# A change to a kernel

A Trainium2 kernel in Tile for eight cores. Each change is traced through the code before it is run; then its result is given, and at the end why.

## The inputs

From the reference program:

~~~python
kernel_name = 'mk_seq_preln_d2_jaxref_r8_7814f9'
~~~

The reference program's inputs, by name, type and shape, before any split over the cores:

~~~text
L0_attn_x: bfloat16 [8, 512, 128]
L0_attn_w: bfloat16 [384, 128]
L0_attn_w_out: bfloat16 [128, 128]
L0_ffn_router_w: bfloat16 [8, 128]
L0_ffn_w1: bfloat16 [8, 128, 512]
L0_ffn_b1: bfloat16 [8, 512]
L0_ffn_w2: bfloat16 [8, 512, 128]
L0_ffn_b2: bfloat16 [8, 128]
L1_attn_w_attn: bfloat16 [128, 144]
L1_attn_w_proj: bfloat16 [128, 128]
L1_ffn_w_freq_real: bfloat16 [128, 128]
L1_ffn_w_freq_imag: bfloat16 [128, 128]
L1_ffn_bias: bfloat16 [128]
~~~

## The kernel

This version passes the check below.

~~~python
import numpy as np
import ml_dtypes
import concourse.bass as bass
from concourse import mybir
F32 = mybir.dt.float32
BF = mybir.dt.bfloat16
ALU = mybir.AluOpType
ACT = mybir.ActivationFunctionType
AX = mybir.AxisListType
SCALE = float(1.0 / np.sqrt(8.0))
CAP = 129
ROUNDS = 3
def input_shard_spec():
    return {"L0_attn_x": (("core_a", "core_b", "hbm"), None, None)}
def _consts():
    n = 128
    i = np.arange(n)
    ident = np.eye(n)
    tri = (i[:, None] <= i[None, :]).astype(np.float64)
    ones = np.ones((n, n))
    blk = (i[:, None] // 8 == i[None, :] // 8).astype(np.float64)
    blk16 = (i[:, None] // 16 == i[None, :] // 16).astype(np.float64)
    ang = 2 * np.pi * ((i[:, None] * i[None, :]) % n) / n
    c, s = np.cos(ang), np.sin(ang)
    return np.concatenate([ident, tri, ones, blk, blk16, c, s, -s], axis=1).astype(ml_dtypes.bfloat16)
def _fconsts():
    p = np.arange(128)
    hm = ((p[:, None] // 8) % 4 == np.arange(4)[None, :]).astype(np.float32)
    kk = ((p % 16) + 1).astype(np.float32)[:, None]
    iota8 = np.broadcast_to(np.arange(8, dtype=np.float32)[None, :], (128, 8))
    selc = ((p[:, None] // 16 == np.arange(8)[None, :]) & (p[:, None] % 16 == 0)).astype(np.float32)
    mh = np.full((128, 4), -0.5, np.float32)
    return np.concatenate([hm, kk, iota8, selc, mh, np.eye(128, dtype=np.float32), np.ones((128, 128), np.float32)], axis=1).astype(np.float32)
def kernel(tc, ins, outs):
    nc = tc.nc
    out = outs[0]
    V, S, P, G = nc.vector, nc.scalar, nc.tensor, nc.gpsimd
    cdram = nc.inline_tensor(_consts(), name="cbf")
    fdram = nc.inline_tensor(_fconsts(), name="cf32")
    with tc.sbuf_pool(name="c", bufs=1) as cp, tc.sbuf_pool(name="w", bufs=2) as wp, \
            tc.psum_pool(name="ps", bufs=1) as pp:
        xb = cp.tile([128, 4, 128], BF, name="xb")
        xv = ins["L0_attn_x"][:, :, :].rearrange("b (c p) d -> p (b c) d", p=128)
        nc.sync.dma_start(out=xb[:, 0:2, :], in_=xv[:, 0:2, :])
        nc.scalar.dma_start(out=xb[:, 2:4, :], in_=xv[:, 2:4, :])
        cs = cp.tile([128, 8 * 128], BF, name="cs")
        nc.sync.dma_start(out=cs[:], in_=cdram[:, :])
        w0 = cp.tile([128, 3, 128], BF, name="w0")
        nc.scalar.dma_start(out=w0[:], in_=ins["L0_attn_w"][:, :].rearrange("(k p) d -> p k d", p=128))
        cf = cp.tile([128, 281], F32, name="cf")
        nc.sync.dma_start(out=cf[:], in_=fdram[:, :])
        wout = cp.tile([128, 128], BF, name="wout")
        nc.sync.dma_start(out=wout[:], in_=ins["L0_attn_w_out"][:, :])
        rw = cp.tile([8, 128], BF, name="rw")
        nc.sync.dma_start(out=rw[:], in_=ins["L0_ffn_router_w"][:, :])
        W1r = [cp.tile([128, 4, 512], BF, name=f"w1r{g}") for g in range(2)]
        W1b = [cp.tile([128, 4, 512], BF, name=f"w1b{g}") for g in range(2)]
        W1 = [cp.tile([128, 4, 512], BF, name=f"w1_{g}") for g in range(2)]
        W2 = [cp.tile([128, 4, 4, 128], BF, name=f"w2_{g}") for g in range(2)]
        w1d = ins["L0_ffn_w1"]
        for g in range(2):
            es = slice(4 * g, 4 * g + 4)
            nc.sync.dma_start(out=W1r[g][:], in_=w1d[es, :, :].rearrange("e d h -> d e h"))
            nc.sync.dma_start(out=W1b[g][:], in_=w1d[es, 127, :][None, :, :].to_broadcast([128, 4, 512]))
            nc.sync.dma_start(out=W1[g][127:128, :, :], in_=ins["L0_ffn_b1"][es, :][None, :, :])
        for g in range(2):
            es = slice(4 * g, 4 * g + 4)
            nc.sync.dma_start(out=W2[g][:], in_=ins["L0_ffn_w2"][es, :, :].rearrange("e (p k) d -> p e k d", k=4))
        b2 = cp.tile([8, 128], BF, name="b2")
        nc.sync.dma_start(out=b2[:], in_=ins["L0_ffn_b2"][:, :])
        wat = cp.tile([128, 144], BF, name="wat")
        nc.sync.dma_start(out=wat[:], in_=ins["L1_attn_w_attn"][:, :])
        wpr = cp.tile([128, 128], BF, name="wpr")
        nc.sync.dma_start(out=wpr[:], in_=ins["L1_attn_w_proj"][:, :])
        wfr = cp.tile([128, 2, 128], BF, name="wfr")
        nc.sync.dma_start(out=wfr[:, 0, :], in_=ins["L1_ffn_w_freq_real"][:, :])
        nc.sync.dma_start(out=wfr[:, 1, :], in_=ins["L1_ffn_w_freq_imag"][:, :])
        fb = cp.tile([1, 128], BF, name="fb")
        nc.sync.dma_start(out=fb[:], in_=ins["L1_ffn_bias"].rearrange("(o d) -> o d", o=1))
        ident, tri, ones, blk, blk16, Cc, Sc, Sn = (cs[:, 128 * i:128 * i + 128] for i in range(8))
        hm = cf[:, 0:4]
        kk = cf[:, 4:5]
        iota8 = cf[:, 5:13]
        selc = cf[:, 13:21]
        mh = cf[:, 21:25]
        idf = cf[:, 25:153]
        onesf = cf[:, 153:281]
        def mm(shape=(128, 512), dt=F32):
            return pp.tile(list(shape), dt, name="mm", tag="mm", bufs=3)
        def unit(shape=(128, 2, 4, 128)):
            return pp.tile(list(shape), F32, name="u", tag="u", bufs=2)
        def sm(shape, dt=F32, name="t", bufs=4):
            return wp.tile(list(shape), dt, name=name, tag=name, bufs=bufs)
        xn1 = cp.tile([128, 4, 128], BF, name="xn1")
        xn2 = cp.tile([128, 4, 128], BF, name="xn2")
        G.memset(xn2[:, :, 127:128], 1.0)
        xnT = cp.tile([128, 4, 128], BF, name="xnT")
        kTx = cp.tile([128, 4, 128], BF, name="kTx")
        kTm = [cp.tile([128, 4, 128], BF, name=f"kTm{i}") for i in range(4)]
        Kt = cp.tile([128, 4, 128], BF, name="Kt")
        Vt = cp.tile([128, 4, 128], BF, name="Vt")
        qsT = cp.tile([128, 4, 128], BF, name="qsT")
        x1 = cp.tile([128, 4, 128], F32, name="x1")
        x2 = cp.tile([128, 4, 128], F32, name="x2")
        xn2T = cp.tile([128, 4, 128], BF, name="xn2T")
        sc = cp.tile([128, 4, 8], F32, name="sc")
        Va = cp.tile([128, 4, 9], BF, name="Va")
        G.memset(Va[:], 1.0)
        def ln(srcs, dsts, n=128):
            k = len(srcs)
            mv = sm([128, k, 2], name=f"mv{k}")
            for i, s in enumerate(srcs):
                st = sm([128, 6], name="st")
                V.bn_stats(out=st[:], in_=s)
                V.bn_aggr(out=mv[:, i, :], in_=st[:])
            ve = sm([128, k], name=f"ve{k}")
            V.tensor_scalar(out=ve[:, :, None], in0=mv[:, :, 1:2], scalar1=1e-5, scalar2=None, op0=ALU.add)
            rs = sm([128, k], name=f"rs{k}")
            G.tensor_tensor(out=rs[:], in0=ve[:], in1=mh[:, 0:k], op=ALU.pow)
            for i, (s, d) in enumerate(zip(srcs, dsts)):
                V.tensor_scalar(out=d[:, 0:n], in0=s[:, 0:n], scalar1=mv[:, i, 0:1], scalar2=rs[:, i:i + 1], op0=ALU.subtract, op1=ALU.mult)
        def transp(srcs, dst, eng):
            t = mm((128, 4, 128), BF)
            for i, s in enumerate(srcs):
                P.transpose(t[:, i, :], s, ident)
            (S.copy if eng is S else V.tensor_copy)(out=dst, in_=t[:, 0:len(srcs), :])
        wT = cp.tile([128, 3, 128], BF, name="wT")
        transp([w0[:, k, :] for k in range(3)], wT[:], S)
        q_exp = []
        for hf in range(2):
            c2 = slice(2 * hf, 2 * hf + 2)
            cc_ = [2 * hf, 2 * hf + 1]
            ln([xb[:, c, :] for c in cc_], [xn1[:, c, :] for c in cc_])
            transp([xn1[:, c, :] for c in cc_], xnT[:, c2, :], S)
            u = unit((128, 2, 512))
            for i, c in enumerate(cc_):
                P.matmul(u[:, i, 0:384], lhsT=xnT[:, c, :], rhs=wT[:].rearrange("p a b -> p (a b)"), start=True, stop=True)
            q3 = u[:, :, 0:128].rearrange("p c (h l) -> p c h l", l=8)
            qm = sm([128, 2, 16], name="qm", bufs=2)
            V.tensor_reduce(out=qm[:], in_=q3, axis=AX.X, op=ALU.max)
            qe = sm([128, 2, 16, 8], name="qe", bufs=2)
            V.tensor_tensor(out=qe[:], in0=q3, in1=qm[:, :, :, None].to_broadcast([128, 2, 16, 8]), op=ALU.subtract)
            ke = sm([128, 2, 128], name="ke", bufs=2)
            S.activation(out=ke[:], in_=u[:, :, 128:256], func=ACT.Exp, scale=SCALE)
            G.tensor_scalar(out=Kt[:, c2, :], in0=ke[:], scalar1=1e-6, scalar2=None, op0=ALU.add)
            S.copy(out=Vt[:, c2, :], in_=u[:, :, 256:384])
            m = mm()
            P.matmul(m[:, 0:256], lhsT=wT[:, 1, :], rhs=xnT[:, c2, :].rearrange("p a b -> p (a b)"), start=True, stop=True)
            S.activation(out=kTx[:, c2, :].rearrange("p a b -> p (a b)"), in_=m[:, 0:256], func=ACT.Exp, scale=SCALE)
            S.activation(out=qe[:], in_=qe[:], func=ACT.Exp, scale=SCALE)
            for i in range(4):
                G.tensor_scalar(out=kTm[i][:, c2, :], in0=kTx[:, c2, :], scalar1=1e-6, scalar2=hm[:, i:i + 1], op0=ALU.add, op1=ALU.mult)
            qsum = sm([128, 2, 16], name="qsum", bufs=2)
            V.tensor_reduce(out=qsum[:], in_=qe[:], axis=AX.X, op=ALU.add)
            kn = mm()
            for i, c in enumerate(cc_):
                for c3 in range(c + 1):
                    P.matmul(kn[:, i * 128:(i + 1) * 128], lhsT=(tri if c3 == c else ones), rhs=Kt[:, c3, :], start=(c3 == 0), stop=(c3 == c))
            den = sm([128, 2, 16, 8], name="den", bufs=2)
            V.tensor_tensor(out=den[:], in0=kn[:, 0:256].rearrange("p (c h l) -> p c h l", c=2, l=8), in1=qsum[:, :, :, None].to_broadcast([128, 2, 16, 8]), op=ALU.mult)
            V.reciprocal(out=den[:], in_=den[:])
            qs = sm([128, 2, 128], BF, name="qs", bufs=2)
            V.tensor_tensor(out=qs[:].rearrange("p a b -> p (a b)"), in0=qe[:].rearrange("p c h l -> p (c h l)"), in1=den[:].rearrange("p c h l -> p (c h l)"), op=ALU.mult)
            transp([qs[:, i, :] for i in range(2)], qsT[:, c2, :], S)
        rwd = cp.tile([8, 128], F32, name="rwd")
        rwh = cp.tile([8, 2, 128], BF, name="rwh")
        rw127 = cp.tile([8, 1], F32, name="rw127")
        G.tensor_copy(out=rw127[:], in_=rw[:, 127:128])
        G.tensor_scalar(out=rwd[:], in0=rw[:], scalar1=rw127[:, 0:1], scalar2=None, op0=ALU.subtract)
        G.tensor_copy(out=rwh[:, 0, :], in_=rwd[:])
        G.tensor_tensor(out=rwh[:, 1, :], in0=rwd[:], in1=rwh[:, 0, :], op=ALU.subtract)
        t = mm((128, 4, 128), BF)
        rwT = cp.tile([128, 2, 8], BF, name="rwT")
        for i in range(2):
            P.transpose(t[:, i, 0:8], rwh[:, i, :], ident[0:8, 0:8])
        V.tensor_copy(out=rwT[:], in_=t[:, 0:2, 0:8])
        for e in range(8):
            G.tensor_tensor(out=W1[e // 4][0:127, e % 4, :], in0=W1r[e // 4][0:127, e % 4, :], in1=W1b[e // 4][0:127, e % 4, :], op=ALU.subtract)
        def l0_chunk(c):
            A = wp.tile([128, 4, 4, 128], BF, name="A", tag="A", bufs=3)
            for g in range(2):
                u = unit()
                for i in range(4):
                    for jj in range(2):
                        j = 2 * g + jj
                        P.matmul(u[:, jj, i, :], lhsT=kTm[i][32 * j:32 * j + 32, c, :], rhs=qsT[32 * j:32 * j + 32, c, :], start=True, stop=True)
                uf = u[:].rearrange("p j i t -> p (j i) t")
                af = A[:, 2 * g:2 * g + 2, :, :].rearrange("p j i t -> p (j i) t")
                if g == 0:
                    V.tensor_tensor(out=af, in0=uf, in1=tri[:, None, :].to_broadcast([128, 8, 128]), op=ALU.mult)
                else:
                    S.copy(out=af, in_=uf)
                    G.affine_select(out=af, in_=af, pattern=[[0, 8], [1, 128]], compare_op=ALU.is_ge, fill=0.0, base=0, channel_multiplier=-1)
            y = pp.tile([128, 512], F32, name="y", tag="y", bufs=1)
            if c > 0:
                st = mm()
                for c3 in range(c):
                    P.matmul(st[:, 0:128], lhsT=Kt[:, c3, :], rhs=Vt[:, c3, :], start=(c3 == 0), stop=(c3 == c - 1))
                Sb = sm([128, 128], BF, name="Sb", bufs=2)
                V.tensor_tensor(out=Sb[:], in0=st[:, 0:128], in1=blk, op=ALU.mult)
                P.matmul(y[:, 0:128], lhsT=qsT[:, c, :], rhs=Sb[:], start=True, stop=False)
            for h in range(16):
                P.matmul(y[:, 8 * h:8 * h + 8], lhsT=A[:, h // 4, h % 4, :], rhs=Vt[:, c, 8 * h:8 * h + 8], start=(c == 0 and h == 0), stop=(h == 15))
            yb = sm([128, 128], BF, name="yb", bufs=2)
            S.copy(out=yb[:], in_=y[:, 0:128])
            yT = sm([128, 1, 128], BF, name="yT", bufs=2)
            transp([yb[:]], yT[:], S)
            m = mm()
            P.matmul(m[:, 0:128], lhsT=yT[:, 0, :], rhs=wout[:], start=True, stop=True)
            V.tensor_tensor(out=x1[:, c, :], in0=m[:, 0:128], in1=xb[:, c, :], op=ALU.add)
        pr = cp.tile([128, 512], F32, name="pr")
        scr = cp.tile([128, 4, 8, 16], F32, name="scr")
        for hf in range(2):
            c2 = slice(2 * hf, 2 * hf + 2)
            cc_ = [2 * hf, 2 * hf + 1]
            for c in cc_:
                l0_chunk(c)
            ln([x1[:, c, :] for c in cc_], [xn2[:, c, :] for c in cc_], n=127)
            transp([xn2[:, c, :] for c in cc_], xn2T[:, c2, :], S)
            m = mm()
            for i, c in enumerate(cc_):
                for k in range(2):
                    P.matmul(m[:, 8 * i:8 * i + 8], lhsT=xn2T[:, c, :], rhs=rwT[:, k, :], start=(k == 0), stop=(k == 1))
            lg = m[:, 0:16].rearrange("p (c e) -> p c e", e=8)
            rm = sm([128, 2], name="rm")
            V.tensor_reduce(out=rm[:], in_=lg, axis=AX.X, op=ALU.max)
            z = sm([128, 2, 8], name="z")
            V.tensor_tensor(out=z[:], in0=lg, in1=rm[:, :, None].to_broadcast([128, 2, 8]), op=ALU.subtract)
            S.activation(out=z[:], in_=z[:], func=ACT.Tanh, scale=0.5)
            dn = sm([128, 2, 8], name="dn")
            V.tensor_scalar(out=dn[:], in0=z[:], scalar1=-1.0, scalar2=1.0, op0=ALU.mult, op1=ALU.add)
            V.reciprocal(out=dn[:], in_=dn[:])
            V.scalar_tensor_tensor(out=z[:], in0=z[:], scalar=1.0, in1=dn[:], op0=ALU.add, op1=ALU.mult)
            V.tensor_reduce(out=rm[:], in_=z[:], axis=AX.X, op=ALU.add)
            V.reciprocal(out=rm[:], in_=rm[:])
            V.tensor_tensor(out=sc[:, c2, :], in0=z[:], in1=rm[:, :, None].to_broadcast([128, 2, 8]), op=ALU.mult)
            V.tensor_copy(out=scr[:, c2, :, :], in_=sc[:, c2, :, None].to_broadcast([128, 2, 8, 16]))
        m = mm()
        for c in range(4):
            P.transpose(m[:, c * 128:(c + 1) * 128], scr[:, c, :, :].rearrange("p e k -> p (e k)"), idf)
        S.copy(out=pr[:], in_=m[:])
        junk = cp.tile([128, 512], F32, name="junk")
        lo = sm([128, 1], name="lo")
        V.memset(lo[:], 0.0)
        w = 1.0
        for r in range(ROUNDS):
            w = w / 17.0
            th = sm([128, 1], name="th")
            if r == 0:
                V.tensor_scalar(out=th[:], in0=kk, scalar1=w, scalar2=None, op0=ALU.mult)
            else:
                V.tensor_scalar(out=th[:], in0=kk, scalar1=w, scalar2=lo[:, 0:1], op0=ALU.mult, op1=ALU.add)
            cnt = sm([128, 1], name="cnt")
            V.tensor_scalar(out=junk[:], in0=pr[:], scalar1=th[:, 0:1], scalar2=None, op0=ALU.is_ge, op1=ALU.add, accum_out=cnt[:])
            sel = sm([128, 1], BF, name="sel")
            V.tensor_scalar(out=sel[:], in0=cnt[:], scalar1=CAP - 0.5, scalar2=None, op0=ALU.is_ge)
            n = mm()
            P.matmul(n[:, 0:1], lhsT=blk16, rhs=sel[:], start=True, stop=True)
            lo2 = sm([128, 1], name="lo")
            V.scalar_tensor_tensor(out=lo2[:], in0=n[:, 0:1], scalar=w, in1=lo[:], op0=ALU.mult, op1=ALU.add)
            lo = lo2
        hi = sm([128, 1], name="hi")
        V.tensor_scalar(out=hi[:], in0=lo[:], scalar1=w, scalar2=None, op0=ALU.add)
        cnh = sm([128, 1], name="cnt")
        V.tensor_scalar(out=junk[:], in0=pr[:], scalar1=hi[:, 0:1], scalar2=None, op0=ALU.is_ge, op1=ALU.add, accum_out=cnh[:])
        V.scalar_tensor_tensor(out=junk[:], in0=pr[:], scalar=hi[:, 0:1], in1=pr[:], op0=ALU.is_lt, op1=ALU.mult)
        m8 = sm([128, 8], name="m8")
        V.max(out=m8[:], in_=junk[:])
        av = sm([128, 7], name="av")
        V.tensor_tensor(out=av[:], in0=m8[:, 0:7], in1=m8[:, 1:8], op=ALU.add)
        oh = sm([128, 7], name="oh")
        V.tensor_scalar(out=oh[:], in0=iota8[:, 0:7], scalar1=cnh[:, 0:1], scalar2=CAP - 1.0, op0=ALU.add, op1=ALU.is_equal)
        thf = sm([128, 1], name="thf")
        oh2 = sm([128, 7], name="oh2")
        V.scalar_tensor_tensor(out=oh2[:], in0=oh[:], scalar=0.5, in1=av[:], op0=ALU.mult, op1=ALU.mult, accum_out=thf[:])
        thD = sm([128, 8], name="thD")
        V.tensor_scalar(out=thD[:], in0=selc, scalar1=thf[:, 0:1], scalar2=None, op0=ALU.mult)
        m = mm()
        P.matmul(m[:, 0:8], lhsT=onesf, rhs=thD[:], start=True, stop=True)
        gates = cp.tile([128, 4, 8], F32, name="gates")
        msk = cp.tile([128, 4, 8], F32, name="msk")
        V.tensor_tensor(out=msk[:], in0=sc[:], in1=m[:, None, 0:8].to_broadcast([128, 4, 8]), op=ALU.is_ge)
        V.tensor_tensor(out=gates[:], in0=sc[:], in1=msk[:], op=ALU.mult)
        hT = [[cp.tile([128, 4, 256], BF, name=f"hT{e}_{hf}") for hf in range(2)] for e in range(8)]
        for hf in range(2):
            xr = xn2T[:, 2 * hf:2 * hf + 2, :].rearrange("p a b -> p (a b)")
            for e in range(8):
                u = unit((128, 4, 256))
                w1e = W1[e // 4][:, e % 4, :].rearrange("d (p k) -> d k p", k=4)
                for k in range(4):
                    P.matmul(u[:, k, :], lhsT=w1e[:, k, :], rhs=xr, start=True, stop=True)
                S.activation(out=hT[e][hf][:], in_=u[:], func=ACT.Gelu)
        m = mm()
        gTb = cp.tile([8, 512], BF, name="gTb")
        for c in range(4):
            P.transpose(m[0:8, c * 128:(c + 1) * 128], gates[:, c, :], idf)
        V.tensor_copy(out=gTb[:], in_=m[0:8, :])
        def moe_out(c):
            m = mm()
            P.matmul(m[:, 0:128], lhsT=gTb[:, c * 128:(c + 1) * 128], rhs=b2[:], start=True, stop=True)
            V.tensor_tensor(out=x2[:, c, :], in0=m[:, 0:128], in1=x1[:, c, :], op=ALU.add)
            for g in range(2):
                yp = mm((128, 4, 128))
                for i in range(4):
                    e = 4 * g + i
                    for k in range(4):
                        P.matmul(yp[:, i, :], lhsT=hT[e][c // 2][:, k, (c % 2) * 128:(c % 2) * 128 + 128], rhs=W2[g][:, i, k, :], start=(k == 0), stop=(k == 3))
                for i in range(4):
                    V.scalar_tensor_tensor(out=x2[:, c, :], in0=yp[:, i, :], scalar=gates[:, c, 4 * g + i:4 * g + i + 1], in1=x2[:, c, :], op0=ALU.mult, op1=ALU.add)
        wkm = cp.tile([128, 4, 4, 4, 8], BF, name="wkm")
        G.memset(wkm[:], 0.0)
        for i in range(4):
            G.tensor_copy(out=wkm[:, i, :, i, :], in_=wat[:, None, 128:136].to_broadcast([128, 4, 8]))
        AT = cp.tile([128, 128], BF, name="AT")
        BT = cp.tile([128, 128], BF, name="BT")
        Mf = cp.tile([128, 128], BF, name="Mf")
        m = mm()
        P.matmul(m[:, 0:128], lhsT=wfr[:, 0, :], rhs=Cc, start=True, stop=False)
        P.matmul(m[:, 0:128], lhsT=wfr[:, 1, :], rhs=Sc, start=False, stop=True)
        V.tensor_scalar(out=AT[:], in0=m[:, 0:128], scalar1=1.0 / 128, scalar2=None, op0=ALU.mult)
        m = mm()
        P.matmul(m[:, 0:128], lhsT=wfr[:, 1, :], rhs=Cc, start=True, stop=False)
        P.matmul(m[:, 0:128], lhsT=wfr[:, 0, :], rhs=Sn, start=False, stop=True)
        V.tensor_scalar(out=BT[:], in0=m[:, 0:128], scalar1=1.0 / 128, scalar2=None, op0=ALU.mult)
        m = mm()
        P.matmul(m[:, 0:128], lhsT=AT[:], rhs=Cc, start=True, stop=False)
        P.matmul(m[:, 0:128], lhsT=BT[:], rhs=Sn, start=False, stop=True)
        V.tensor_copy(out=Mf[:], in_=m[:, 0:128])
        xn3 = cp.tile([128, 4, 128], BF, name="xn3")
        xn3T = cp.tile([128, 4, 128], BF, name="xn3T")
        q1T = cp.tile([128, 4, 128], BF, name="q1T")
        k1m = cp.tile([128, 4, 4, 128], BF, name="k1m")
        og = [cp.tile([128, 128], BF, name=f"og{c}") for c in range(4)]
        every = [cp.tile([128, 8, 128], BF, name=f"every{c}") for c in range(4)]
        def l1_prep(c):
            ln([x2[:, c, :]], [xn3[:, c, :]])
            transp([xn3[:, c, :]], xn3T[:, c:c + 1, :], V)
            m = mm()
            P.matmul(m[:, 0:128], lhsT=wat[:, 0:128], rhs=xn3T[:, c, :], start=True, stop=True)
            P.matmul(m[:, 128:136], lhsT=xn3T[:, c, :], rhs=wat[:, 136:144], start=True, stop=True)
            V.tensor_copy(out=q1T[:, c, :], in_=m[:, 0:128])
            V.tensor_copy(out=Va[:, c, 0:8], in_=m[:, 128:136])
            m = mm((128, 4, 128))
            for i in range(4):
                P.matmul(m[:, i, :], lhsT=wkm[:, i, :, :, :].rearrange("p a b c -> p (a b c)"), rhs=xn3T[:, c, :], start=True, stop=True)
            V.tensor_copy(out=k1m[:, c, :, :], in_=m[:])
        def l1_attn(c):
            y = pp.tile([128, 512], F32, name="y", tag="y", bufs=1)
            for sb in range(c + 1):
                Pt = wp.tile([128, 4, 4, 128], BF, name="Pt", tag="A", bufs=3)
                for g in range(2):
                    u = unit()
                    for i in range(4):
                        for jj in range(2):
                            j = 2 * g + jj
                            P.matmul(u[:, jj, i, :], lhsT=k1m[32 * j:32 * j + 32, sb, i, :], rhs=q1T[32 * j:32 * j + 32, c, :], start=True, stop=True)
                    pf = Pt[:, 2 * g:2 * g + 2, :, :].rearrange("p j i t -> p (j i) t")
                    S.activation(out=pf, in_=u[:].rearrange("p j i t -> p (j i) t"), func=ACT.Exp, scale=SCALE)
                    if sb == c:
                        if g == 0:
                            G.affine_select(out=pf, in_=pf, pattern=[[0, 8], [1, 128]], compare_op=ALU.is_ge, fill=0.0, base=0, channel_multiplier=-1)
                        else:
                            V.tensor_tensor(out=pf, in0=pf, in1=tri[:, None, :].to_broadcast([128, 8, 128]), op=ALU.mult)
                for h in range(16):
                    P.matmul(y[:, 9 * h:9 * h + 9], lhsT=Pt[:, h // 4, h % 4, :], rhs=Va[:, sb, :], start=(sb == 0 and h == 0), stop=(sb == c and h == 15), skip_group_check=True)
            return y
        def l1_tail(c, y):
            y9 = y[:, 0:144].rearrange("p (h n) -> p h n", n=9)
            rd = sm([128, 16], name="rd")
            V.reciprocal(out=rd[:, :, None], in_=y9[:, :, 8:9])
            yb = sm([128, 128], BF, name="yb", bufs=2)
            V.tensor_tensor(out=yb[:].rearrange("p (h l) -> p h l", l=8), in0=y9[:, :, 0:8], in1=rd[:, :, None].to_broadcast([128, 16, 8]), op=ALU.mult)
            yT = sm([128, 1, 128], BF, name="yT", bufs=2)
            transp([yb[:]], yT[:], V)
            m = mm()
            P.matmul(m[:, 0:128], lhsT=yT[:, 0, :], rhs=wpr[:], start=True, stop=True)
            x3 = sm([128, 128], name="x3", bufs=2)
            V.tensor_tensor(out=x3[:], in0=m[:, 0:128], in1=x2[:, c, :], op=ALU.add)
            xn = sm([128, 128], BF, name="xn4", bufs=2)
            ln([x3[:]], [xn[:]])
            xnT4 = sm([128, 1, 128], BF, name="xnT4", bufs=2)
            transp([xn[:]], xnT4[:], V)
            m = mm()
            P.matmul(m[:, 0:128], lhsT=xnT4[:, 0, :], rhs=Mf[:], start=True, stop=False)
            P.matmul(m[:, 0:128], lhsT=ones[0:1, :], rhs=fb[:], start=False, stop=True)
            V.tensor_tensor(out=og[c][:], in0=m[:, 0:128], in1=x3[:], op=ALU.add)
        ov = out[:, :, :].rearrange("b (c p) d -> c p b d", p=128)
        with tc.collective(replica_groups=[list(range(8))], shared_outs=[t[:] for t in every], sems=4) as cc:
            for c in range(4):
                moe_out(c)
                l1_prep(c)
            for c in range(4):
                y = l1_attn(c)
                l1_tail(c, y)
                cc.remote_dma_broadcast_einops(every[c][:], og[c][:], remote_sem=cc.sems[c], repeat="R p f -> S p R f")
                cc.wait_inc(cc.sems[c], 16, acquire=[every[c][:]])
                nc.sync.dma_start(out=ov[c, :, 0:4, :], in_=every[c][:, 0:4, :])
                nc.sync.dma_start(out=ov[c, :, 4:8, :], in_=every[c][:, 4:8, :])
~~~

## The check

Each version is built for the chip and then run in the instruction-level simulator with its race detector on. The run must end, and the outputs must be finite and agree with the reference within bounds. A version can fail by a data race, a semaphore race, a deadlock, NaN or inf, wrong values, a read of memory that it has not written, or a refusal by the build. The simulator fills memory that was never written with NaN and refuses most reads of bytes that still belong to an earlier tile. Tile gives a tile its slot at its first write; tiles of one tag take their slots in the order in which the code first writes them, while other ready work may be reordered; a deadlock over slots is found when the kernel is built.

## Change 1, to the kernel above

~~~diff
--- before.py
+++ after.py
@@ -22,15 +22,18 @@
     blk16 = (i[:, None] // 16 == i[None, :] // 16).astype(np.float64)
     ang = 2 * np.pi * ((i[:, None] * i[None, :]) % n) / n
     c, s = np.cos(ang), np.sin(ang)
-    return np.concatenate([ident, tri, ones, blk, blk16, c, s, -s], axis=1).astype(ml_dtypes.bfloat16)
+    tri64 = np.zeros((n, n))
+    tri64[:, :64] = (i[:, None] % 64 <= np.arange(64)[None, :])
+    cen = np.eye(n) - 1.0 / n
+    return np.concatenate([ident, tri, ones, blk, blk16, c, s, -s, tri64, cen], axis=1).astype(ml_dtypes.bfloat16)
 def _fconsts():
     p = np.arange(128)
     hm = ((p[:, None] // 8) % 4 == np.arange(4)[None, :]).astype(np.float32)
     kk = ((p % 16) + 1).astype(np.float32)[:, None]
-    iota8 = np.broadcast_to(np.arange(8, dtype=np.float32)[None, :], (128, 8))
+    iota9 = np.broadcast_to(np.arange(-1, 8, dtype=np.float32)[None, :], (128, 9))
     selc = ((p[:, None] // 16 == np.arange(8)[None, :]) & (p[:, None] % 16 == 0)).astype(np.float32)
     mh = np.full((128, 4), -0.5, np.float32)
-    return np.concatenate([hm, kk, iota8, selc, mh, np.eye(128, dtype=np.float32), np.ones((128, 128), np.float32)], axis=1).astype(np.float32)
+    return np.concatenate([hm, kk, selc, mh, np.eye(128, dtype=np.float32), np.ones((128, 128), np.float32), iota9], axis=1).astype(np.float32)
 def kernel(tc, ins, outs):
     nc = tc.nc
     out = outs[0]
@@ -43,11 +46,11 @@
         xv = ins["L0_attn_x"][:, :, :].rearrange("b (c p) d -> p (b c) d", p=128)
         nc.sync.dma_start(out=xb[:, 0:2, :], in_=xv[:, 0:2, :])
         nc.scalar.dma_start(out=xb[:, 2:4, :], in_=xv[:, 2:4, :])
-        cs = cp.tile([128, 8 * 128], BF, name="cs")
+        cs = cp.tile([128, 10 * 128], BF, name="cs")
         nc.sync.dma_start(out=cs[:], in_=cdram[:, :])
         w0 = cp.tile([128, 3, 128], BF, name="w0")
         nc.scalar.dma_start(out=w0[:], in_=ins["L0_attn_w"][:, :].rearrange("(k p) d -> p k d", p=128))
-        cf = cp.tile([128, 281], F32, name="cf")
+        cf = cp.tile([128, 282], F32, name="cf")
         nc.sync.dma_start(out=cf[:], in_=fdram[:, :])
         wout = cp.tile([128, 128], BF, name="wout")
         nc.sync.dma_start(out=wout[:], in_=ins["L0_attn_w_out"][:, :])
@@ -75,16 +78,17 @@
         wfr = cp.tile([128, 2, 128], BF, name="wfr")
         nc.sync.dma_start(out=wfr[:, 0, :], in_=ins["L1_ffn_w_freq_real"][:, :])
         nc.sync.dma_start(out=wfr[:, 1, :], in_=ins["L1_ffn_w_freq_imag"][:, :])
-        fb = cp.tile([1, 128], BF, name="fb")
-        nc.sync.dma_start(out=fb[:], in_=ins["L1_ffn_bias"].rearrange("(o d) -> o d", o=1))
-        ident, tri, ones, blk, blk16, Cc, Sc, Sn = (cs[:, 128 * i:128 * i + 128] for i in range(8))
+        fb = cp.tile([128, 128], BF, name="fb")
+        nc.sync.dma_start(out=fb[:], in_=ins["L1_ffn_bias"].rearrange("(o d) -> o d", o=1).to_broadcast([128, 128]))
+        ident, tri, ones, blk, blk16, Cc, Sc, Sn, tri64, cen = (cs[:, 128 * i:128 * i + 128] for i in range(10))
+        tri64 = tri64[:, 0:64]
         hm = cf[:, 0:4]
         kk = cf[:, 4:5]
-        iota8 = cf[:, 5:13]
-        selc = cf[:, 13:21]
-        mh = cf[:, 21:25]
-        idf = cf[:, 25:153]
-        onesf = cf[:, 153:281]
+        selc = cf[:, 5:13]
+        mh = cf[:, 13:17]
+        idf = cf[:, 17:145]
+        onesf = cf[:, 145:273]
+        iota9 = cf[:, 273:282]
         def mm(shape=(128, 512), dt=F32):
             return pp.tile(list(shape), dt, name="mm", tag="mm", bufs=3)
         def unit(shape=(128, 2, 4, 128)):
@@ -117,8 +121,9 @@
             V.tensor_scalar(out=ve[:, :, None], in0=mv[:, :, 1:2], scalar1=1e-5, scalar2=None, op0=ALU.add)
             rs = sm([128, k], name=f"rs{k}")
             G.tensor_tensor(out=rs[:], in0=ve[:], in1=mh[:, 0:k], op=ALU.pow)
-            for i, (s, d) in enumerate(zip(srcs, dsts)):
+            for i, (s, d) in enumerate(zip(srcs, dsts or [])):
                 V.tensor_scalar(out=d[:, 0:n], in0=s[:, 0:n], scalar1=mv[:, i, 0:1], scalar2=rs[:, i:i + 1], op0=ALU.subtract, op1=ALU.mult)
+            return mv, ve, rs
         def transp(srcs, dst, eng):
             t = mm((128, 4, 128), BF)
             for i, s in enumerate(srcs):
@@ -126,7 +131,7 @@
             (S.copy if eng is S else V.tensor_copy)(out=dst, in_=t[:, 0:len(srcs), :])
         wT = cp.tile([128, 3, 128], BF, name="wT")
         transp([w0[:, k, :] for k in range(3)], wT[:], S)
-        q_exp = []
+        rq = cp.tile([128, 4, 16], F32, name="rq")
         for hf in range(2):
             c2 = slice(2 * hf, 2 * hf + 2)
             cc_ = [2 * hf, 2 * hf + 1]
@@ -140,28 +145,29 @@
             V.tensor_reduce(out=qm[:], in_=q3, axis=AX.X, op=ALU.max)
             qe = sm([128, 2, 16, 8], name="qe", bufs=2)
             V.tensor_tensor(out=qe[:], in0=q3, in1=qm[:, :, :, None].to_broadcast([128, 2, 16, 8]), op=ALU.subtract)
-            ke = sm([128, 2, 128], name="ke", bufs=2)
-            S.activation(out=ke[:], in_=u[:, :, 128:256], func=ACT.Exp, scale=SCALE)
-            G.tensor_scalar(out=Kt[:, c2, :], in0=ke[:], scalar1=1e-6, scalar2=None, op0=ALU.add)
-            S.copy(out=Vt[:, c2, :], in_=u[:, :, 256:384])
             m = mm()
             P.matmul(m[:, 0:256], lhsT=wT[:, 1, :], rhs=xnT[:, c2, :].rearrange("p a b -> p (a b)"), start=True, stop=True)
             S.activation(out=kTx[:, c2, :].rearrange("p a b -> p (a b)"), in_=m[:, 0:256], func=ACT.Exp, scale=SCALE)
+            ke = sm([128, 2, 128], BF, name="ke", bufs=2)
+            S.activation(out=ke[:], in_=u[:, :, 128:256], func=ACT.Exp, scale=SCALE)
+            V.tensor_scalar(out=Kt[:, c2, :], in0=ke[:], scalar1=1e-6, scalar2=None, op0=ALU.add)
             S.activation(out=qe[:], in_=qe[:], func=ACT.Exp, scale=SCALE)
-            for i in range(4):
-                G.tensor_scalar(out=kTm[i][:, c2, :], in0=kTx[:, c2, :], scalar1=1e-6, scalar2=hm[:, i:i + 1], op0=ALU.add, op1=ALU.mult)
-            qsum = sm([128, 2, 16], name="qsum", bufs=2)
-            V.tensor_reduce(out=qsum[:], in_=qe[:], axis=AX.X, op=ALU.add)
+            S.copy(out=Vt[:, c2, :], in_=u[:, :, 256:384])
             kn = mm()
             for i, c in enumerate(cc_):
                 for c3 in range(c + 1):
                     P.matmul(kn[:, i * 128:(i + 1) * 128], lhsT=(tri if c3 == c else ones), rhs=Kt[:, c3, :], start=(c3 == 0), stop=(c3 == c))
-            den = sm([128, 2, 16, 8], name="den", bufs=2)
-            V.tensor_tensor(out=den[:], in0=kn[:, 0:256].rearrange("p (c h l) -> p c h l", c=2, l=8), in1=qsum[:, :, :, None].to_broadcast([128, 2, 16, 8]), op=ALU.mult)
-            V.reciprocal(out=den[:], in_=den[:])
+            lk = sm([128, 256], name="lk", bufs=2)
+            S.activation(out=lk[:], in_=kn[:, 0:256], func=ACT.Ln)
+            S.activation(out=lk[:], in_=lk[:], func=ACT.Exp, scale=-1.0)
+            for i in range(4):
+                V.tensor_scalar(out=kTm[i][:, c2, :], in0=kTx[:, c2, :], scalar1=1e-6, scalar2=hm[:, i:i + 1], op0=ALU.add, op1=ALU.mult)
             qs = sm([128, 2, 128], BF, name="qs", bufs=2)
-            V.tensor_tensor(out=qs[:].rearrange("p a b -> p (a b)"), in0=qe[:].rearrange("p c h l -> p (c h l)"), in1=den[:].rearrange("p c h l -> p (c h l)"), op=ALU.mult)
+            V.tensor_tensor(out=qs[:].rearrange("p a b -> p (a b)"), in0=qe[:].rearrange("p c h l -> p (c h l)"), in1=lk[:], op=ALU.mult)
             transp([qs[:, i, :] for i in range(2)], qsT[:, c2, :], S)
+            qsum = sm([128, 2, 16], name="qsum", bufs=2)
+            V.tensor_reduce(out=qsum[:], in_=qe[:], axis=AX.X, op=ALU.add)
+            V.reciprocal(out=rq[:, c2, :], in_=qsum[:])
         rwd = cp.tile([8, 128], F32, name="rwd")
         rwh = cp.tile([8, 2, 128], BF, name="rwh")
         rw127 = cp.tile([8, 1], F32, name="rw127")
@@ -177,32 +183,29 @@
         for e in range(8):
             G.tensor_tensor(out=W1[e // 4][0:127, e % 4, :], in0=W1r[e // 4][0:127, e % 4, :], in1=W1b[e // 4][0:127, e % 4, :], op=ALU.subtract)
         def l0_chunk(c):
-            A = wp.tile([128, 4, 4, 128], BF, name="A", tag="A", bufs=3)
-            for g in range(2):
-                u = unit()
-                for i in range(4):
-                    for jj in range(2):
-                        j = 2 * g + jj
-                        P.matmul(u[:, jj, i, :], lhsT=kTm[i][32 * j:32 * j + 32, c, :], rhs=qsT[32 * j:32 * j + 32, c, :], start=True, stop=True)
-                uf = u[:].rearrange("p j i t -> p (j i) t")
-                af = A[:, 2 * g:2 * g + 2, :, :].rearrange("p j i t -> p (j i) t")
-                if g == 0:
-                    V.tensor_tensor(out=af, in0=uf, in1=tri[:, None, :].to_broadcast([128, 8, 128]), op=ALU.mult)
-                else:
-                    S.copy(out=af, in_=uf)
-                    G.affine_select(out=af, in_=af, pattern=[[0, 8], [1, 128]], compare_op=ALU.is_ge, fill=0.0, base=0, channel_multiplier=-1)
+            A = wp.tile([128, 16, 64], BF, name="A", tag="A", bufs=3)
+            u = unit((128, 16, 64))
+            for i in range(4):
+                for a in range(2):
+                    for j in range(4):
+                        P.matmul(u[64 * a:64 * a + 64, 4 * j + i, :], lhsT=kTm[i][32 * j:32 * j + 32, c, 64 * a:64 * a + 64], rhs=qsT[32 * j:32 * j + 32, c, 64 * a:64 * a + 64], start=True, stop=True)
+            V.tensor_tensor(out=A[:], in0=u[:], in1=tri64[:, None, :].to_broadcast([128, 16, 64]), op=ALU.mult)
             y = pp.tile([128, 512], F32, name="y", tag="y", bufs=1)
-            if c > 0:
-                st = mm()
-                for c3 in range(c):
-                    P.matmul(st[:, 0:128], lhsT=Kt[:, c3, :], rhs=Vt[:, c3, :], start=(c3 == 0), stop=(c3 == c - 1))
-                Sb = sm([128, 128], BF, name="Sb", bufs=2)
-                V.tensor_tensor(out=Sb[:], in0=st[:, 0:128], in1=blk, op=ALU.mult)
-                P.matmul(y[:, 0:128], lhsT=qsT[:, c, :], rhs=Sb[:], start=True, stop=False)
-            for h in range(16):
-                P.matmul(y[:, 8 * h:8 * h + 8], lhsT=A[:, h // 4, h % 4, :], rhs=Vt[:, c, 8 * h:8 * h + 8], start=(c == 0 and h == 0), stop=(h == 15))
+            st = mm()
+            for a in range(2):
+                parts = [(c3, 128) for c3 in range(c)] + ([(c, 64)] if a else [])
+                for n, (c3, kr) in enumerate(parts):
+                    P.matmul(st[:, a * 128:a * 128 + 128], lhsT=Kt[0:kr, c3, :], rhs=Vt[0:kr, c3, :], start=(n == 0), stop=(n == len(parts) - 1))
+            Sb = sm([128, 2, 128], BF, name="Sb", bufs=2)
+            a0 = 1 if c == 0 else 0
+            V.tensor_tensor(out=Sb[:, a0:, :], in0=st[:, a0 * 128:256].rearrange("p (a m) -> p a m", m=128), in1=blk[:, None, :].to_broadcast([128, 2 - a0, 128]), op=ALU.mult)
+            for a in range(2):
+                if a >= a0:
+                    P.matmul(y[64 * a:64 * a + 64, 0:128], lhsT=qsT[:, c, 64 * a:64 * a + 64], rhs=Sb[:, a, :], start=True, stop=False)
+                for h in range(16):
+                    P.matmul(y[64 * a:64 * a + 64, 8 * h:8 * h + 8], lhsT=A[64 * a:64 * a + 64, h, :], rhs=Vt[64 * a:64 * a + 64, c, 8 * h:8 * h + 8], start=(a < a0 and h == 0), stop=(h == 15))
             yb = sm([128, 128], BF, name="yb", bufs=2)
-            S.copy(out=yb[:], in_=y[:, 0:128])
+            V.tensor_tensor(out=yb[:].rearrange("p (h l) -> p h l", l=8), in0=y[:, 0:128].rearrange("p (h l) -> p h l", l=8), in1=rq[:, c, :, None].to_broadcast([128, 16, 8]), op=ALU.mult)
             yT = sm([128, 1, 128], BF, name="yT", bufs=2)
             transp([yb[:]], yT[:], S)
             m = mm()
@@ -235,52 +238,64 @@
             V.reciprocal(out=rm[:], in_=rm[:])
             V.tensor_tensor(out=sc[:, c2, :], in0=z[:], in1=rm[:, :, None].to_broadcast([128, 2, 8]), op=ALU.mult)
             V.tensor_copy(out=scr[:, c2, :, :], in_=sc[:, c2, :, None].to_broadcast([128, 2, 8, 16]))
-        m = mm()
+        pT = mm()
         for c in range(4):
-            P.transpose(m[:, c * 128:(c + 1) * 128], scr[:, c, :, :].rearrange("p e k -> p (e k)"), idf)
-        S.copy(out=pr[:], in_=m[:])
+            P.transpose(pT[:, c * 128:(c + 1) * 128], scr[:, c, :, :].rearrange("p e k -> p (e k)"), idf)
+        S.copy(out=pr[:], in_=pT[:])
         junk = cp.tile([128, 512], F32, name="junk")
-        lo = sm([128, 1], name="lo")
-        V.memset(lo[:], 0.0)
-        w = 1.0
+        junk2 = cp.tile([128, 512], F32, name="junk2")
+        w = 1.0 / 17.0
+        lo = None
+        th = sm([128, 1], name="th")
+        V.tensor_scalar(out=th[:], in0=kk, scalar1=w, scalar2=None, op0=ALU.mult)
         for r in range(ROUNDS):
-            w = w / 17.0
-            th = sm([128, 1], name="th")
-            if r == 0:
-                V.tensor_scalar(out=th[:], in0=kk, scalar1=w, scalar2=None, op0=ALU.mult)
-            else:
-                V.tensor_scalar(out=th[:], in0=kk, scalar1=w, scalar2=lo[:, 0:1], op0=ALU.mult, op1=ALU.add)
+            w2 = w / 17.0
             cnt = sm([128, 1], name="cnt")
-            V.tensor_scalar(out=junk[:], in0=pr[:], scalar1=th[:, 0:1], scalar2=None, op0=ALU.is_ge, op1=ALU.add, accum_out=cnt[:])
+            V.tensor_scalar(out=junk[:], in0=pT[:], scalar1=th[:, 0:1], scalar2=None, op0=ALU.is_ge, op1=ALU.add, accum_out=cnt[:])
             sel = sm([128, 1], BF, name="sel")
             V.tensor_scalar(out=sel[:], in0=cnt[:], scalar1=CAP - 0.5, scalar2=None, op0=ALU.is_ge)
             n = mm()
             P.matmul(n[:, 0:1], lhsT=blk16, rhs=sel[:], start=True, stop=True)
+            base = sm([128, 1], name="base")
+            last = r == ROUNDS - 1
+            if lo is None:
+                V.tensor_scalar(out=base[:], in0=kk, scalar1=w2, scalar2=None, op0=ALU.mult)
+            elif last:
+                V.tensor_scalar(out=base[:], in0=lo[:], scalar1=w, scalar2=None, op0=ALU.add)
+            else:
+                V.tensor_scalar(out=base[:], in0=kk, scalar1=w2, scalar2=lo[:, 0:1], op0=ALU.mult, op1=ALU.add)
+            th = sm([128, 1], name="th")
+            V.scalar_tensor_tensor(out=th[:], in0=n[:, 0:1], scalar=w, in1=base[:], op0=ALU.mult, op1=ALU.add)
             lo2 = sm([128, 1], name="lo")
-            V.scalar_tensor_tensor(out=lo2[:], in0=n[:, 0:1], scalar=w, in1=lo[:], op0=ALU.mult, op1=ALU.add)
+            if lo is None:
+                V.tensor_scalar(out=lo2[:], in0=n[:, 0:1], scalar1=w, scalar2=None, op0=ALU.mult)
+            elif not last:
+                V.scalar_tensor_tensor(out=lo2[:], in0=n[:, 0:1], scalar=w, in1=lo[:], op0=ALU.mult, op1=ALU.add)
             lo = lo2
-        hi = sm([128, 1], name="hi")
-        V.tensor_scalar(out=hi[:], in0=lo[:], scalar1=w, scalar2=None, op0=ALU.add)
+            w = w2
+        hi = th
         cnh = sm([128, 1], name="cnt")
-        V.tensor_scalar(out=junk[:], in0=pr[:], scalar1=hi[:, 0:1], scalar2=None, op0=ALU.is_ge, op1=ALU.add, accum_out=cnh[:])
-        V.scalar_tensor_tensor(out=junk[:], in0=pr[:], scalar=hi[:, 0:1], in1=pr[:], op0=ALU.is_lt, op1=ALU.mult)
+        V.scalar_tensor_tensor(out=junk[:], in0=pT[:], scalar=hi[:, 0:1], in1=pr[:], op0=ALU.is_lt, op1=ALU.mult)
+        V.tensor_scalar(out=junk2[:], in0=pT[:], scalar1=hi[:, 0:1], scalar2=None, op0=ALU.is_ge, op1=ALU.add, accum_out=cnh[:])
         m8 = sm([128, 8], name="m8")
         V.max(out=m8[:], in_=junk[:])
-        av = sm([128, 7], name="av")
-        V.tensor_tensor(out=av[:], in0=m8[:, 0:7], in1=m8[:, 1:8], op=ALU.add)
-        oh = sm([128, 7], name="oh")
-        V.tensor_scalar(out=oh[:], in0=iota8[:, 0:7], scalar1=cnh[:, 0:1], scalar2=CAP - 1.0, op0=ALU.add, op1=ALU.is_equal)
+        oh9 = sm([128, 9], name="oh9")
+        G.tensor_scalar(out=oh9[:], in0=iota9, scalar1=cnh[:, 0:1], scalar2=CAP - 1.0, op0=ALU.add, op1=ALU.is_equal)
+        oh = sm([128, 8], name="oh")
+        G.tensor_tensor(out=oh[:], in0=oh9[:, 0:8], in1=oh9[:, 1:9], op=ALU.add)
         thf = sm([128, 1], name="thf")
-        oh2 = sm([128, 7], name="oh2")
-        V.scalar_tensor_tensor(out=oh2[:], in0=oh[:], scalar=0.5, in1=av[:], op0=ALU.mult, op1=ALU.mult, accum_out=thf[:])
+        oh2 = sm([128, 8], name="oh2")
+        V.scalar_tensor_tensor(out=oh2[:], in0=oh[:], scalar=0.5, in1=m8[:], op0=ALU.mult, op1=ALU.mult, accum_out=thf[:])
         thD = sm([128, 8], name="thD")
         V.tensor_scalar(out=thD[:], in0=selc, scalar1=thf[:, 0:1], scalar2=None, op0=ALU.mult)
         m = mm()
         P.matmul(m[:, 0:8], lhsT=onesf, rhs=thD[:], start=True, stop=True)
         gates = cp.tile([128, 4, 8], F32, name="gates")
+        gatb = cp.tile([128, 4, 8], BF, name="gatb")
         msk = cp.tile([128, 4, 8], F32, name="msk")
         V.tensor_tensor(out=msk[:], in0=sc[:], in1=m[:, None, 0:8].to_broadcast([128, 4, 8]), op=ALU.is_ge)
         V.tensor_tensor(out=gates[:], in0=sc[:], in1=msk[:], op=ALU.mult)
+        G.tensor_copy(out=gatb[:], in_=gates[:])
         hT = [[cp.tile([128, 4, 256], BF, name=f"hT{e}_{hf}") for hf in range(2)] for e in range(8)]
         for hf in range(2):
             xr = xn2T[:, 2 * hf:2 * hf + 2, :].rearrange("p a b -> p (a b)")
@@ -290,23 +305,26 @@
                 for k in range(4):
                     P.matmul(u[:, k, :], lhsT=w1e[:, k, :], rhs=xr, start=True, stop=True)
                 S.activation(out=hT[e][hf][:], in_=u[:], func=ACT.Gelu)
-        m = mm()
-        gTb = cp.tile([8, 512], BF, name="gTb")
-        for c in range(4):
-            P.transpose(m[0:8, c * 128:(c + 1) * 128], gates[:, c, :], idf)
-        V.tensor_copy(out=gTb[:], in_=m[0:8, :])
-        def moe_out(c):
-            m = mm()
-            P.matmul(m[:, 0:128], lhsT=gTb[:, c * 128:(c + 1) * 128], rhs=b2[:], start=True, stop=True)
+        gTb = cp.tile([8, 4, 128], BF, name="gTb")
+        def moe_mm(c):
+            u = unit((128, 8, 128))
+            for e in range(8):
+                for k in range(4):
+                    P.matmul(u[:, e, :], lhsT=hT[e][c // 2][:, k, (c % 2) * 128:(c % 2) * 128 + 128], rhs=W2[e // 4][:, e % 4, k, :], start=(k == 0), stop=(k == 3))
+            return u
+        def moe_out(c, u):
+            tb = sm([128, 8, 128], BF, name="tb", bufs=2)
+            V.tensor_tensor(out=tb[:, 0:5, :], in0=u[:, 0:5, :], in1=gates[:, c, 0:5, None].to_broadcast([128, 5, 128]), op=ALU.mult)
+            for e in range(5, 8):
+                S.activation(out=tb[:, e, :], in_=u[:, e, :], func=ACT.Copy, scale=gates[:, c, e:e + 1])
+            m = mm((128, 128), BF)
+            P.transpose(m[0:8, :], gatb[:, c, :], ident)
+            V.tensor_copy(out=gTb[:, c, :], in_=m[0:8, :])
+            m = mm()
+            for e in range(8):
+                P.matmul(m[:, 0:128], lhsT=ident, rhs=tb[:, e, :], start=(e == 0), stop=False)
+            P.matmul(m[:, 0:128], lhsT=gTb[:, c, :], rhs=b2[:], start=False, stop=True)
             V.tensor_tensor(out=x2[:, c, :], in0=m[:, 0:128], in1=x1[:, c, :], op=ALU.add)
-            for g in range(2):
-                yp = mm((128, 4, 128))
-                for i in range(4):
-                    e = 4 * g + i
-                    for k in range(4):
-                        P.matmul(yp[:, i, :], lhsT=hT[e][c // 2][:, k, (c % 2) * 128:(c % 2) * 128 + 128], rhs=W2[g][:, i, k, :], start=(k == 0), stop=(k == 3))
-                for i in range(4):
-                    V.scalar_tensor_tensor(out=x2[:, c, :], in0=yp[:, i, :], scalar=gates[:, c, 4 * g + i:4 * g + i + 1], in1=x2[:, c, :], op0=ALU.mult, op1=ALU.add)
         wkm = cp.tile([128, 4, 4, 4, 8], BF, name="wkm")
         G.memset(wkm[:], 0.0)
         for i in range(4):
@@ -326,24 +344,43 @@
         P.matmul(m[:, 0:128], lhsT=AT[:], rhs=Cc, start=True, stop=False)
         P.matmul(m[:, 0:128], lhsT=BT[:], rhs=Sn, start=False, stop=True)
         V.tensor_copy(out=Mf[:], in_=m[:, 0:128])
+        Mc = cp.tile([128, 128], BF, name="Mc")
+        m = mm()
+        P.matmul(m[:, 0:128], lhsT=cen, rhs=Mf[:], start=True, stop=True)
+        V.tensor_copy(out=Mc[:], in_=m[:, 0:128])
+        wpT = cp.tile([128, 1, 128], BF, name="wpT")
+        transp([wpr[:]], wpT[:], V)
+        WP = cp.tile([128, 2, 128], BF, name="WP")
+        G.tensor_copy(out=WP[:, 0, :], in_=wpr[:])
+        m = mm()
+        P.matmul(m[:, 0:128], lhsT=wpT[:, 0, :], rhs=Mc[:], start=True, stop=True)
+        V.tensor_copy(out=WP[:, 1, :], in_=m[:, 0:128])
         xn3 = cp.tile([128, 4, 128], BF, name="xn3")
         xn3T = cp.tile([128, 4, 128], BF, name="xn3T")
         q1T = cp.tile([128, 4, 128], BF, name="q1T")
         k1m = cp.tile([128, 4, 4, 128], BF, name="k1m")
         og = [cp.tile([128, 128], BF, name=f"og{c}") for c in range(4)]
         every = [cp.tile([128, 8, 128], BF, name=f"every{c}") for c in range(4)]
+        x2b = cp.tile([128, 4, 128], F32, name="x2b")
+        xM = cp.tile([128, 4, 128], F32, name="xM")
         def l1_prep(c):
-            ln([x2[:, c, :]], [xn3[:, c, :]])
+            mv, ve, rs = ln([x2[:, c, :]], [xn3[:, c, :]])
             transp([xn3[:, c, :]], xn3T[:, c:c + 1, :], V)
             m = mm()
             P.matmul(m[:, 0:128], lhsT=wat[:, 0:128], rhs=xn3T[:, c, :], start=True, stop=True)
             P.matmul(m[:, 128:136], lhsT=xn3T[:, c, :], rhs=wat[:, 136:144], start=True, stop=True)
             V.tensor_copy(out=q1T[:, c, :], in_=m[:, 0:128])
+            m2 = mm((128, 4, 128))
+            for i in range(4):
+                P.matmul(m2[:, i, :], lhsT=wkm[:, i, :, :, :].rearrange("p a b c -> p (a b c)"), rhs=xn3T[:, c, :], start=True, stop=True)
+            V.tensor_copy(out=k1m[:, c, :, :], in_=m2[:])
             V.tensor_copy(out=Va[:, c, 0:8], in_=m[:, 128:136])
-            m = mm((128, 4, 128))
-            for i in range(4):
-                P.matmul(m[:, i, :], lhsT=wkm[:, i, :, :, :].rearrange("p a b c -> p (a b c)"), rhs=xn3T[:, c, :], start=True, stop=True)
-            V.tensor_copy(out=k1m[:, c, :, :], in_=m[:])
+            sd = sm([128, 1], name="sd")
+            V.tensor_tensor(out=sd[:], in0=ve[:], in1=rs[:], op=ALU.mult)
+            m = mm()
+            P.matmul(m[:, 0:128], lhsT=xn3T[:, c, :], rhs=Mc[:], start=True, stop=True)
+            V.tensor_scalar(out=xM[:, c, :], in0=m[:, 0:128], scalar1=sd[:, 0:1], scalar2=None, op0=ALU.mult)
+            G.tensor_tensor(out=x2b[:, c, :], in0=x2[:, c, :], in1=fb[:], op=ALU.add)
         def l1_attn(c):
             y = pp.tile([128, 512], F32, name="y", tag="y", bufs=1)
             for sb in range(c + 1):
@@ -373,21 +410,19 @@
             yT = sm([128, 1, 128], BF, name="yT", bufs=2)
             transp([yb[:]], yT[:], V)
             m = mm()
-            P.matmul(m[:, 0:128], lhsT=yT[:, 0, :], rhs=wpr[:], start=True, stop=True)
+            P.matmul(m[:, 0:256], lhsT=yT[:, 0, :], rhs=WP[:].rearrange("p a b -> p (a b)"), start=True, stop=True)
             x3 = sm([128, 128], name="x3", bufs=2)
             V.tensor_tensor(out=x3[:], in0=m[:, 0:128], in1=x2[:, c, :], op=ALU.add)
-            xn = sm([128, 128], BF, name="xn4", bufs=2)
-            ln([x3[:]], [xn[:]])
-            xnT4 = sm([128, 1, 128], BF, name="xnT4", bufs=2)
-            transp([xn[:]], xnT4[:], V)
-            m = mm()
-            P.matmul(m[:, 0:128], lhsT=xnT4[:, 0, :], rhs=Mf[:], start=True, stop=False)
-            P.matmul(m[:, 0:128], lhsT=ones[0:1, :], rhs=fb[:], start=False, stop=True)
-            V.tensor_tensor(out=og[c][:], in0=m[:, 0:128], in1=x3[:], op=ALU.add)
+            mv, ve, rs = ln([x3[:]], None)
+            z = sm([128, 128], name="z4", bufs=2)
+            V.tensor_tensor(out=z[:], in0=m[:, 128:256], in1=xM[:, c, :], op=ALU.add)
+            x3b = sm([128, 128], name="x3b", bufs=2)
+            V.tensor_tensor(out=x3b[:], in0=m[:, 0:128], in1=x2b[:, c, :], op=ALU.add)
+            V.scalar_tensor_tensor(out=og[c][:], in0=z[:], scalar=rs[:, 0:1], in1=x3b[:], op0=ALU.mult, op1=ALU.add)
         ov = out[:, :, :].rearrange("b (c p) d -> c p b d", p=128)
         with tc.collective(replica_groups=[list(range(8))], shared_outs=[t[:] for t in every], sems=4) as cc:
             for c in range(4):
-                moe_out(c)
+                moe_out(c, moe_mm(c))
                 l1_prep(c)
             for c in range(4):
                 y = l1_attn(c)
@@ -395,4 +430,4 @@
                 cc.remote_dma_broadcast_einops(every[c][:], og[c][:], remote_sem=cc.sems[c], repeat="R p f -> S p R f")
                 cc.wait_inc(cc.sems[c], 16, acquire=[every[c][:]])
                 nc.sync.dma_start(out=ov[c, :, 0:4, :], in_=every[c][:, 0:4, :])
-                nc.sync.dma_start(out=ov[c, :, 4:8, :], in_=every[c][:, 4:8, :])
+                (nc.scalar if c == 3 else nc.sync).dma_start(out=ov[c, :, 4:8, :], in_=every[c][:, 4:8, :])
~~~

### Trace

1. Hunks in order.
 - `_consts` gains `tri64` and `cen`, so `cs` becomes 10*128 wide. `iota8` becomes `iota9`, moved to the end of `cf` (282).
 - `fb` becomes a [128,128] broadcast load.
 - `ln` returns `mv, ve, rs` and accepts `dsts=None`.
 - Layer 0 prep: `ke` is bf16, `lk` is exp(-ln(kn)), and `rq` holds 1/qsum.
 - `l0_chunk`: 64-blocks, one `u` of (128,16,64), two-part `st`/`Sb`, `y` in halves.
 - Search: `pT` stays in PSUM, with new `base`, `th`, `junk2`, `oh9`.
 - MoE: `moe_mm` and `moe_out`, with `tb`, `gatb`, `gTb` of [8,4,128].
 - Layer 1: `Mc`, `WP`, `xM`, `x2b`, and a tail without the second transpose.
 - The last store of c == 3 moves to the scalar queue.

2. Constants. Widths 4+1+8+4+128+128+9 = 282, and the slices 0:4, 4:5, 5:13, 13:17, 17:145, 145:273, 273:282 match the concatenation order. In `cs`, indices 8 and 9 are `tri64` and `cen`. The value 1-1/128 = 127/128 is exact in bf16. This closes.

3. PSUM space. `mm` takes 3 banks. `u` has 2 slots of 4096 bytes, since (128,16,64) and (128,8,128) in fp32 are both 4096, which makes 4 banks. `y` takes 1. The total is 8, as before.

4. Layer 0 prep. `kn` is a running sum of positive exponentials, so `Ln` has a positive input. `lk` is [128,256] and `qe` flattens to 2*16*8 = 256. Normalisation by `qsum` moves to `rq[:, c, :, None]`, applied to row t of `y`; both have t on partitions, so the algebra holds. `rq[:, c2, :]` is written for both halves before the `l0_chunk` reads. `ke` in bf16 loses little, because `Kt` is bf16 anyway.

5. `l0_chunk` indices. For i=1, a=1, j=2 the output is `u[64:128, 9, :]`, with operands from partitions 64:96 and columns 64:128. Head 9 covers dims 72..79, which is 32*2+8*1. `tri64[p,t]` is p%64 <= t. Values are right.

6. `l0_chunk` banks. Does each row tile keep its own bank? One head occupies 64*4 = 256 bytes, so head indices 0..7 fill bank 0 of `u` and 8..15 fill bank 1. The index is `4 * j + i`:
 - j=0 gives 0..3 and j=1 gives 4..7, both bank 0.
 - j=2 gives 8..11 and j=3 gives 12..15, both bank 1.

 The innermost loop is `for j in range(4)`. At i=0, a=0 the first two matmuls are j=0, from SBUF partitions 0:32 into `u[0:64, 0, :]`, and j=1, from partitions 32:64 into `u[0:64, 4, :]`. The row groups differ (32j), while the bank and the quadrants 0 and 1 are the same.

7. Does anything separate those two? The Trainium skill's tensor engine page states that matmuls in distinct row groups run concurrently, about 4 ns apart. Its PSUM page states that two TensorE writes from different row tiles of one tiling mode into one bank and quadrant raise `PSUM_COLLISION`, at 4 or more fp32 columns per matmul, and that software must synchronise them. Here 64 columns are written. Tile gives two TensorE instructions queue order only, which does not cover row tiles. No semaphore stands between j=0 and j=1. In the removed code, `u[:, jj, i, :]` put jj=0 in bank 0 and jj=1 in bank 1 within each `u`, so each row tile had its own bank. The pairing recurs 8 times for each bank pair in every chunk, from c=0 on. The suspicion stands: a PSUM bank conflict.

8. `y` and `st`. For c=0, a=0 the start at h==0 clears quadrants 0-1. For a=1, the `Sb` matmul with `start=True` clears quadrants 2-3. The head matmuls use rows 64a and columns 64a, so a=0 and a=1 sit in different quadrants. `st` parts for c=0: a=0 is empty and is not read, since `a0` = 1. For c=3, a=1 there are three full blocks plus 64 rows; the row groups overlap, so no separate row tiles meet there. The half groups occupy disjoint columns and finish in turn.

9. Search. Does `pT` starve `n = mm()`? `pT` holds one of three slots through all rounds; the three `n` tiles take their turns in the other two, because slots come from a free pool and each `n` is read within its round. No cycle results. Values: r=0 gives `th` = n*w + kk*w2 and `lo2` = n*w. r=1 adds `lo`. r=2 gives n*w + lo + w, the old `hi`. The final `lo2` is never written, but it is never read either. `scalar_tensor_tensor` has one PSUM input (`pT`) and one SBUF input (`pr`), which is legal.

10. Threshold. For cnh=126, `oh9` is 1 at value 2, index 3, so `oh` is 1 at 2 and 3, and half of m8[2]+m8[3] results. The old code gave the same. GpSimd operands there are all in SBUF.

11. MoE. `u[:, e, :]` puts four experts in each bank, and each group finishes before the next starts; all have 128 rows. VectorE reads e=0..4 and ScalarE reads e=5..7, so both touch bank 1; Tile serialises two engines within one bank of a tensor. `gatb` is written before its transpose, whose output tile is bf16 like its input. The final sum runs start at e=0, stop at the bias.

12. Layer 1. `ve*rs` is sqrt(var+eps), so `xM` is the centred x2 times Mf. `WP[:,1]` is wpr·Mc. `x2b` carries the bias. Adding and scaling by the new `rs` reproduces the LN followed by Mf. `m` and `m2` coexist in three slots. GpSimd reads only `x2`, `fb` and `wpr`, all SBUF.

13. Final store: `every[c]` is acquired by `wait_inc` before both queues read it. Nothing overlaps there.

14. Weighing. The arithmetic, slots and reads of written bytes all close. One fault remains: `u[64 * a:64 * a + 64, 4 * j + i, :]` lets row tiles j=0 and 1 (and 2 and 3) write one bank in the same quadrants with no order between them. It is met in the first `l0_chunk`. The uncertainty is whether the simulator models row-tile concurrency; if it does not, everything else points to a pass. The forecast is a PSUM bank conflict.

Verdict before the run: it fails with a data race (chance of passing: 38 in 100).

### Result

The version failed with a data race.

~~~text
concourse.bass_interp.WorkerRaceCondition: Worker process crashed during simulation: 1 (exit code 1), 2 (exit code 1), 3 (exit code 1), 4 (exit code 1), 5 (exit code 1), 6 (exit code 1), 7 (exit code 1), 8 (exit code 1)
Worker 1 raised bass_rust.PsumBankConflict: PSUM bank conflict (core 0): PE WRITE(u_299) and the earlier PE WRITE(u_299) both use PSUM bank 3, partitions 0-31, and nothing orders them: the earlier instruction is PE instruction #42 and engine PE is only synchronized with PE instructions through #30. PSUM collision: two Tensor Engine matmuls from different row tiles (stationary operands at SBUF partitions 0 and 32, tiling mode 32x64) write the same PSUM bank quadrant (partitions 0-63 and 0-63) without ordering. The PE array runs different row tiles of one tiling mode concurrently; on trn2 this i [cut]
Prior Instruction I-300 :  PE Matmult out=[dt.float32@u_299_set:[[1024, 64], [1, 64]]] in=[dt.bfloat16@qsT_154_set:[[512, 32], [1, 64]], dt.bfloat16@kTm0_148_set:[[512, 32], [1, 64]]] start_tensor_calc=True stop_tensor_calc=True tile_size=(32, 64) tile_position=(0, 0) ldweights=False  layer=timed_kernel
Current Instruction I-301 :  PE Matmult out=[dt.float32@u_299_set+256:[[1024, 64], [1, 64]]] in=[dt.bfloat16@qsT_154_set+16384:[[512, 32], [1, 64]], dt.bfloat16@kTm0_148_set+16384:[[512, 32], [1, 64]]] start_tensor_calc=True stop_tensor_calc=True tile_size=(32, 64) tile_position=(32, 0) ldweights=False  layer=timed_kernel
Prior Instruction Traceback:
File "kernel.py", line 220, in kernel
l0_chunk(c)
File "kernel.py", line 191, in l0_chunk
P.matmul(u[64 * a:64 * a + 64, 4 * j + i, :], lhsT=kTm[i][32 * j:32 * j + 32, c, 64 * a:64 * a + 64], rhs=qsT[32 * j:32 * j + 32, c, 64 * a:64 * a + 64], start=True, stop=True)
~~~

## Trying a fix

Steps 6 and 7 already found this fault. I-300 (`tile_position=(0, 0)`, j=0) writes `u_299` at offset 0; I-301 (`tile_position=(32, 0)`, j=1) writes at +256, element 64*4, hence the same bank 3 and quadrants 0-1. Row tiles 2 and 3 repeat it. Each j needs its own bank.

~~~diff
--- before.py
+++ after.py
@@ -185,10 +185,12 @@
         def l0_chunk(c):
             A = wp.tile([128, 16, 64], BF, name="A", tag="A", bufs=3)
-            u = unit((128, 16, 64))
-            for i in range(4):
-                for a in range(2):
-                    for j in range(4):
-                        P.matmul(u[64 * a:64 * a + 64, 4 * j + i, :], lhsT=kTm[i][32 * j:32 * j + 32, c, 64 * a:64 * a + 64], rhs=qsT[32 * j:32 * j + 32, c, 64 * a:64 * a + 64], start=True, stop=True)
-            V.tensor_tensor(out=A[:], in0=u[:], in1=tri64[:, None, :].to_broadcast([128, 16, 64]), op=ALU.mult)
+            for g in range(2):
+                u = unit((128, 8, 128))
+                for i in range(4):
+                    for a in range(2):
+                        for jj in range(2):
+                            j = 2 * g + jj
+                            P.matmul(u[64 * a:64 * a + 64, 4 * jj + i, 0:64], lhsT=kTm[i][32 * j:32 * j + 32, c, 64 * a:64 * a + 64], rhs=qsT[32 * j:32 * j + 32, c, 64 * a:64 * a + 64], start=True, stop=True)
+                V.tensor_tensor(out=A[:, 8 * g:8 * g + 8, :], in0=u[:, :, 0:64], in1=tri64[:, None, :].to_broadcast([128, 8, 64]), op=ALU.mult)
             y = pp.tile([128, 512], F32, name="y", tag="y", bufs=1)
             st = mm()
~~~

With 128 columns per head, jj=0 fills bank 0 and jj=1 bank 1 of each `u`, and the two g tiles take the two slots, so no bank holds two row tiles. A slot is rewritten only after VectorE has read it. PSUM stays at eight banks, and `A` is fully written as head 8g+4jj+i. The remaining risk is a second fault after the first chunk: the 64-row matmuls into `y`, the search, or rounding in the router. Those closed in the trace, so a pass is likelier. Chance of passing: 77 in 100.

The patched version passed the check.

The run confirms that the cause was the only fault the check met: with each row tile in its own bank, the rest of change 1 passes. The patched version was not run on a chip. The patch cures the fault by layout, without an added wait. "Each j needs its own bank" is stricter than the rule: row tiles may also share a bank and quadrant if their writes are ordered. It gives up the single score tile per chunk: each chunk takes both `u` slots and two multiplies by `tri64`, with half of each bank unused.

## Why change 1 failed

The deciding rule is on the PSUM page of the Trainium skill: TensorE writes from different row tiles of one tiling mode into one bank and quadrant collide, and software must order them or keep them apart. Before the change, `u[:, jj, i, :]` gave each row tile its own bank (4 × 128 × 4 = 2048 bytes). The fault is real on a chip too: that page measured error 1004 at four or more columns, and 64 are written here.

The trace in hindsight. The forecast before the first run was right. Steps 6 and 7 decided it: banks counted per head, then row tiles paired in the same quadrants, with the former one-bank-per-`jj` layout named as what had protected them. Step 7's "8 times for each bank pair" recounts correctly as 4 values of i times 2 of a. Step 8 holds: the head matmuls' outputs for a = 0 and a = 1 sit in different quadrants, and in `st` the operands `Kt[0:kr, c3, :]` all start at partition 0, so no separate row tiles meet there. Step 12's "GpSimd reads only `x2`, `fb` and `wpr`" holds only for the instructions that the change adds there; GpSimd also reads `ve`, `mh`, `wat` and the `Pt` tiles in layer 1, all in SBUF, so its conclusion stands. The result settles step 14's doubt whether the simulator models row-tile concurrency: it does. The pass of the patched version bears out step 14's view that the rest of the change closes.

To carry over. When matmuls are repacked into a smaller PSUM tile, compute the bank of each output and check that matmuls of one tiling mode whose stationary operands start at different row tiles do not share a bank and quadrant without an order between them.
